# A change to a kernel

A Trainium2 kernel in raw Bass. Each change is traced through the code before it is run; then its result is given, and at the end why.

## The inputs

The reference program's inputs, by name, type and shape:

~~~text
r_dense: float32 [2048, 13]
r_sparse_idx: int32 [2048, 26]
L0_rec_emb_tables: float32 [26, 12500, 64]
L0_rec_dw1: float32 [13, 64]
L0_rec_db1: float32 [64]
L0_rec_dw2: float32 [64, 64]
L0_rec_db2: float32 [64]
L0_rec_ow1: float32 [2079, 512]
L0_rec_ob1: float32 [512]
L0_rec_ow2: float32 [512, 256]
L0_rec_ob2: float32 [256]
L0_rec_ow3: float32 [256, 128]
L0_rec_ob3: float32 [128]
L0_rec_ow4: float32 [128, 1]
L0_rec_ob4: float32 [1]
~~~

## The kernel

This version passes the check below.

~~~python
from contextlib import ExitStack
import numpy as np
import concourse.bass as bass
from concourse import mybir
F32 = mybir.dt.float32
I32 = mybir.dt.int32
U32 = mybir.dt.uint32
U8 = mybir.dt.uint8
ALU = mybir.AluOpType
ACT = mybir.ActivationFunctionType
P = 128
GROUPS = [(0, 4), (4, 8), (8, 12), (12, 13)]
SP_TILES = [2, 4, 5, 7, 8, 10, 12, 13, 15]
ROW_TILES = SP_TILES
SP_ROWS = 32
BATCHES = [(0, 4), (4, 8), (8, 12), (12, 14), (14, 15), (15, 16)]
LAST = BATCHES[-1][0]
LAST_GROUPS = [(0, 4), (4, 8), (8, 10), (10, 12), (12, 13)]
def kernel_body(
    nc: bass.Bass,
    dense_t: bass.AP,
    idx: bass.AP,
    first: bass.AP,
    row_idx: bass.AP,
    table: bass.AP,
    dw1: bass.AP,
    dw2: bass.AP,
    ow1: bass.AP,
    ow1_pairs: bass.AP,
    ow2: bass.AP,
    ow3: bass.AP,
    ow4: bass.AP,
    biases: bass.AP,
    ident: bass.AP,
    out: bass.AP,
    V: int,
):
    ND, B = dense_t.shape
    D = dw1.shape[1]
    H1, H2, H3 = ow1.shape[1], ow2.shape[1], ow3.shape[1]
    TILES = B // P
    ROW_BYTES = 4 * D
    NF = idx.shape[2]
    NP = NF // 2
    SLOTS = NF + 1
    NDELTA = (SLOTS - 1) // 2
    NPAIR = SLOTS * NDELTA
    QUAD = 32
    PC = 3
    PR = ow1_pairs.shape[0] // PC
    M1, M2 = H1 // P, H2 // P
    CHUNK = 512
    RING = 4
    NG = len(GROUPS)
    N = max(b - a for a, b in BATCHES) * P
    SETS = P // QUAD
    HALF = QUAD // 2
    GCOLS = SETS * SLOTS
    assert PR * PC >= NPAIR + 1 and PR <= P and 2 * D == P and H3 == P and H1 == CHUNK and GROUPS[-1][1] == NP
    assert TILES == BATCHES[-1][1] == 16
    with ExitStack() as ctx:
        def sb(name, shape, dt=F32):
            return ctx.enter_context(nc.sbuf_tensor(name, shape, dt))
        def psum(name, shape):
            return ctx.enter_context(nc.psum_tensor(name, shape, F32))
        def sem(name):
            return ctx.enter_context(nc.semaphore(name))
        tr_ps = psum("tr_ps", [P, 2, CHUNK])
        gram_ps = psum("gram_ps", [P, SETS, CHUNK])
        l1_ps = [psum(f"l1_ps{i}", [P, CHUNK]) for i in range(2)]
        first_sb = sb("first_sb", [P, 2, NF], I32)
        idx_raw = sb("idx_raw", [P, TILES, NF], I32)
        wrap = sb("wrap", [P, TILES, NF])
        idx_f = sb("idx_f", [P, TILES, NF])
        rows = sb("rows", [P, TILES, NF], U32)
        row_raw = sb("row_raw", [len(ROW_TILES), P], I32)
        row_wrap = sb("row_wrap", [len(ROW_TILES), P])
        row_f = sb("row_f", [len(ROW_TILES), P])
        row_n = sb("row_n", [len(ROW_TILES), P])
        row_of = sb("row_of", [len(ROW_TILES), P], I32)
        row_pair = sb("row_pair", [P, len(ROW_TILES), 2 * D])
        emb = sb("emb", [P, RING, NP, 2 * D])
        feat = [sb(f"feat{i}", [P, NP, P]) for i in range(2)]
        slots = [sb(f"slots{i}", [P, HALF, SETS, QUAD]) for i in range(2)]
        gram_c = sb("gram_c", [P, QUAD, SLOTS])
        gram_b = [sb(f"gram_b{i}", [P, SLOTS + NDELTA, QUAD]) for i in range(2)]
        pairs_b = [sb(f"pairs_b{i}", [P, PC * PR]) for i in range(2)]
        pairs = [sb(f"pairs{i}", [PR, PC, P]) for i in range(2)]
        dense_sb = sb("dense_sb", [ND, B])
        dense_h = sb("dense_h", [D, B])
        dense_e = sb("dense_e", [D, B])
        dw1_sb = sb("dw1_sb", [ND, D])
        dw2_sb = sb("dw2_sb", [D, D])
        w1_sb = sb("w1_sb", [P, NP, H1])
        w1d_sb = sb("w1d_sb", [D, H1])
        w1p_sb = sb("w1p_sb", [PR, PC, H1])
        w2_sb = sb("w2_sb", [P, M1, H2])
        w3_sb = sb("w3_sb", [P, M2, H3])
        w4_sb = sb("w4_sb", [P, 1])
        bias_sb = sb("bias_sb", [P, 6])
        ident_sb = sb("ident_sb", [P, P])
        h1 = [sb(f"h1_{i}", [P, H1]) for i in range(2)]
        h1t = [sb(f"h1t{i}", [P, M1, N]) for i in range(2)]
        h2 = sb("h2", [P, M2, N])
        h3 = sb("h3", [P, N])
        y = sb("y", [1, B])
        OB2, OB3, DB1, DB2, OB4 = 0, M2, M2 + 1, M2 + 2, M2 + 3
        first_in = sem("first_in")
        idx_in = sem("idx_in")
        dense_w_in = sem("dense_w_in")
        ident_in = sem("ident_in")
        w1_in = [sem(f"w1_in{n}") for n in range(NG)]
        w1x_in = sem("w1x_in")
        w234_in = sem("w234_in")
        gathered = [[sem(f"gathered{r}_{n}") for n in range(NG)] for r in range(RING)]
        row_gathered = [sem(f"row_gathered{i}") for i in range(len(ROW_TILES))]
        row_idx_in = sem("row_idx_in")
        row_step = sem("row_step")
        last_gathered = [sem(f"last_gathered{i}") for i in range(2)]
        out_stored = sem("out_stored")
        idx_step = sem("idx_step")
        rows_in = sem("rows_in")
        consts_in = sem("consts_in")
        dense1_done = sem("dense1_done")
        dense2_done = sem("dense2_done")
        dense_h_ready = sem("dense_h_ready")
        dense_e_ready = sem("dense_e_ready")
        transposed = sem("transposed")
        feat_act = sem("feat_act")
        feat_dve = sem("feat_dve")
        dense_slot = sem("dense_slot")
        slots_act = sem("slots_act")
        slots_dve = sem("slots_dve")
        gram_done = sem("gram_done")
        gram_act = sem("gram_act")
        gram_dve = sem("gram_dve")
        gram_turned = sem("gram_turned")
        gram_ext = sem("gram_ext")
        pairs_picked = sem("pairs_picked")
        pairs_turned = sem("pairs_turned")
        pairs_in = sem("pairs_in")
        l1_done = sem("l1_done")
        h1_ready = sem("h1_ready")
        h1_turned = sem("h1_turned")
        h1t_ready = sem("h1t_ready")
        l2_done = sem("l2_done")
        l3_done = sem("l3_done")
        l4_done = sem("l4_done")
        upper_out = sem("upper_out")
        last_picked = sem("last_picked")
        last_ext = sem("last_ext")
        last_l1 = sem("last_l1")
        last_h1 = sem("last_h1")
        last_l2 = sem("last_l2")
        last_h2 = sem("last_h2")
        last_l3 = sem("last_l3")
        last_h3 = sem("last_h3")
        last_l4 = sem("last_l4")
        last_y = sem("last_y")
        table_bytes = table.bitcast(U8).rearrange("(o v) d -> o (v d)", o=1)
        w1_dram = ow1[D:D + NP * P, :].rearrange("(k p) n -> p k n", p=P)
        def row_numbers(engine, first, count):
            i, p = divmod(first, P)
            return nc.values_load_multi_w_load_instructions(
                row_of[i:i + 1, p:p + count], engines=[engine], min_val=0, max_val=(NF * V - 1) * ROW_BYTES,
                skip_runtime_bounds_check_because="DVE clamps every row number")[1]
        block = ctx.enter_context(nc.Block())
        def end_stage(t):
            if 4 <= t < 12:
                return divmod(t - 4, 4)
            return {12: (2, 0), 13: (2, 2), 14: (3, 2)}.get(t)
        def mid_stages(t):
            return {13: [(2, 1)], 14: [(2, 3), (3, 0), (3, 1)]}.get(t, [])
        def groups(t):
            return LAST_GROUPS if t == LAST else GROUPS
        def out_count(stage):
            return 4 * stage[0] + stage[1] + 1
        def upper_ps(b, s):
            if b == 3 and s < 2:
                return gram_ps[:, 2 + s, :]
            if b == 4:
                return l1_ps[0][:] if s == 1 else gram_ps[:, 3, :]
            return tr_ps[:, 1, :]
        def last_ps(s):
            return l1_ps[0][:] if s == 1 else tr_ps[:, 0 if s == 2 else 1, :]
        def upper_cols(b):
            return (BATCHES[b][1] - BATCHES[b][0]) * P
        @block.sync
        def _(sp):
            sp.dma_start(first_sb[:], first).then_inc(first_in, 16)
            sp.dma_start(ident_sb[:], ident).then_inc(ident_in, 16)
            for n, (a, b) in enumerate(GROUPS):
                sp.dma_start(w1_sb[:, a:b, :], w1_dram[:, a:b, :]).then_inc(w1_in[n], 16)
            sp.dma_start(w1d_sb[:], ow1[0:D, :]).then_inc(w1x_in, 16)
            sp.dma_start(w1p_sb[:], ow1_pairs.rearrange("(c r) n -> r c n", r=PR)).then_inc(w1x_in, 16)
            sp.wait_ge(row_step, 4)
            for i in range(len(SP_TILES)):
                for p in range(0, P, SP_ROWS):
                    r = row_numbers(mybir.EngineType.SP, i * P + p, SP_ROWS)
                    for k in range(SP_ROWS):
                        sp.dma_start(row_pair[p + k:p + k + 1, i, D:2 * D].bitcast(U8),
                                     table_bytes[:, bass.ds(r[k], ROW_BYTES)]).then_inc(row_gathered[i], 16)
            for b, (a, e) in enumerate(BATCHES):
                if a == LAST:
                    sp.wait_ge(last_y, 1)
                else:
                    sp.wait_ge(upper_out, 4 * b + 4)
                sp.dma_start(out[a * P:e * P, :].rearrange("b o -> o b"), y[:, a * P:e * P]).then_inc(out_stored, 16)
            sp.wait_ge(out_stored, 16 * len(BATCHES))
        @block.gpsimd
        def _(pool):
            for t in range(TILES):
                pool.wait_ge(rows_in, min(t, 1) + 1)
                if t >= 1:
                    pool.wait_ge(transposed, (t - 1) * NG + 1)
                for n, (a, b) in enumerate(GROUPS):
                    by_row = n == NG - 1 and t in ROW_TILES
                    for c in range(2 * a, 2 * b - by_row):
                        home = row_pair[:, ROW_TILES.index(t)] if by_row else emb[:, t % RING, c // 2]
                        pool.indirect_dma_start(
                            out=home[:, c % 2 * D:(c % 2 + 1) * D], out_offset=None, in_=table,
                            in_offset=bass.IndirectOffsetOnAxis(ap=rows[:, t, c:c + 1], axis=0),
                        ).then_inc(last_gathered[(c // 2 - a) // 2] if t == LAST and n == 2 else gathered[t % RING][n], 16)
        @block.vector
        def _(dve):
            step = 0
            for a, b in ((0, 1), (1, TILES)):
                if a == 0:
                    dve.wait_ge(first_in, 16)
                    r = first_sb[:, 1:2, :]
                else:
                    dve.wait_ge(idx_in, 16)
                    r = idx_raw[:, a:b, :]
                w, f = wrap[:, a:b, :], idx_f[:, a:b, :]
                base = first_sb[:, 0:1, :].to_broadcast([P, b - a, NF])
                nc.vector.tensor_scalar(w, r, 0.0, float(V), ALU.is_lt, ALU.mult).then_inc(idx_step, 1)
                dve.wait_ge(idx_step, step + 1)
                nc.vector.scalar_tensor_tensor(out=f, in0=r, scalar=float(-V), in1=w,
                                               op0=ALU.max, op1=ALU.add).then_inc(idx_step, 1)
                dve.wait_ge(idx_step, step + 2)
                nc.vector.scalar_tensor_tensor(out=rows[:, a:b, :], in0=f, scalar=float(V - 1), in1=base,
                                               op0=ALU.min, op1=ALU.add).then_inc(rows_in, 1)
                step += 2
            dve.wait_ge(row_idx_in, 16)
            nc.vector.tensor_scalar(row_wrap[:], row_raw[:], 0.0, float(V), ALU.is_lt, ALU.mult).then_inc(row_step, 1)
            dve.wait_ge(row_step, 1)
            nc.vector.scalar_tensor_tensor(out=row_f[:], in0=row_raw[:], scalar=float(-V), in1=row_wrap[:],
                                           op0=ALU.max, op1=ALU.add).then_inc(row_step, 1)
            dve.wait_ge(row_step, 2)
            nc.vector.tensor_scalar(row_n[:], row_f[:], float(V - 1), float((NF - 1) * V),
                                    ALU.min, ALU.add).then_inc(row_step, 1)
            dve.wait_ge(row_step, 3)
            nc.vector.tensor_single_scalar(row_of[:], row_n[:], float(ROW_BYTES), ALU.mult).then_inc(row_step, 1)
            for i in range(2):
                nc.vector.memset(slots[i][:, :, :, SLOTS:QUAD], 0.0).then_inc(consts_in, 1)
                nc.vector.memset(pairs_b[i][:, NPAIR:NPAIR + 1], 1.0).then_inc(consts_in, 1)
                nc.vector.memset(pairs_b[i][:, NPAIR + 1:PC * PR], 0.0).then_inc(consts_in, 1)
            dve.wait_ge(dense_w_in, 4 * 16)
            def evac_features(t, n):
                a, b = groups(t)[n]
                src = tr_ps[:, n % 2, 0:(b - a) * P].rearrange("p (k c) -> p k c", c=P)
                dve.wait_ge(transposed, t * NG + n + 1)
                nc.vector.tensor_copy(feat[t % 2][:, a:b, :], src).then_inc(feat_dve, 1)
            def group_slots(t, n):
                a, b = groups(t)[n]
                dve.wait_ge(transposed, t * NG + n + 1)
                for half, base in ((0, a), (1, NP + a)):
                    src = tr_ps[half * D:(half + 1) * D, n % 2, 0:(b - a) * P].rearrange(
                        "p (k c h j) -> p h j c k", k=b - a, h=2, j=HALF)
                    for h in range(2):
                        last = nc.vector.tensor_copy(slots[t % 2][h * D:(h + 1) * D, :, :, base:base + b - a], src[:, h])
                last.then_inc(slots_dve, 1)
            def pairs_copy(t):
                dve.wait_ge(pairs_turned, t + 1)
                nc.vector.tensor_copy(pairs[t % 2][:], tr_ps[0:PR, 0, 0:PC * P].rearrange(
                    "p (c b) -> p c b", b=P)).then_inc(pairs_in, 1)
            def hidden1_turn(t):
                dve.wait_ge(h1_turned, t + 1)
                b = sum(t >= e for _, e in BATCHES)
                c = (t - BATCHES[b][0]) * P
                nc.vector.tensor_copy(h1t[b % 2][:, :, c:c + P],
                                      l1_ps[t % 2][:].rearrange("p (m b) -> p m b", b=P)).then_inc(h1t_ready, 1)
            def gram_copies(t, half):
                dve.wait_ge(gram_done, 2 * t + half + 1)
                if half == 0 and t >= 1:
                    dve.wait_ge(gram_turned, t)
                for q in (2, 3):
                    rows_q = slice(q * QUAD, (q + 1) * QUAD)
                    src = gram_ps[rows_q, :, 0:SETS * GCOLS].rearrange(
                        "p (h k) (r c g) -> p h k r c g", h=2, r=SETS, c=SETS)[:, :, :, :, q, :]
                    dst = gram_c[rows_q].rearrange("p (h w k r) g -> p h w k r g", h=2, w=2, k=2)[:, :, half]
                    last = nc.vector.tensor_copy(dst, src)
                last.then_inc(gram_dve, 1)
            def turn_gram(t):
                dve.wait_ge(gram_act, 2 * t + 2)
                dve.wait_ge(gram_dve, 2 * t + 2)
                if t >= 2:
                    dve.wait_ge(pairs_picked, t - 1)
                nc.vector.transpose(gram_b[t % 2][:, 0:SLOTS, :],
                                    gram_c[:].rearrange("p i g -> p g i")).then_inc(gram_turned, 1)
            def hidden2(b):
                n = upper_cols(b)
                dve.wait_ge(l2_done, 2 * b + 2)
                nc.vector.tensor_scalar(h2[:, 1, 0:n], upper_ps(b, 1)[:, 0:n], bias_sb[:, OB2 + 1:OB2 + 2], 0.0,
                                        ALU.add, ALU.max).then_inc(upper_out, 1)
            def turn_last_gram():
                dve.wait_ge(gram_done, 2 * LAST + 1)
                src = gram_ps[:, 0:2, :].rearrange("p k (j g) -> p g (k j)", g=QUAD)[:, 0:SLOTS, :]
                nc.vector.transpose(gram_b[LAST % 2][:, 0:SLOTS, :], src).then_inc(gram_turned, 1)
            def pick_high_pairs():
                g = gram_b[LAST % 2]
                dve.wait_ge(gram_turned, LAST + 1)
                nc.vector.tensor_copy(g[:, SLOTS:SLOTS + NDELTA, SLOTS - NDELTA:SLOTS],
                                      g[:, 0:NDELTA, SLOTS - NDELTA:SLOTS]).then_inc(last_ext, 1)
                dve.wait_ge(last_ext, 1)
                flat = g[:].rearrange("p g f -> p (g f)")
                n = NDELTA + 1
                src = bass.AP(tensor=flat.tensor, offset=flat.offset + QUAD + n * (QUAD + 1),
                              ap=[flat.ap[0], [QUAD + 1, SLOTS - n], [QUAD, NDELTA]])
                nc.vector.tensor_copy(pairs_b[LAST % 2][:, n * NDELTA:NPAIR].rearrange("p (s d) -> p s d", d=NDELTA),
                                      src).then_inc(last_picked, 1)
            def last_hidden2():
                dve.wait_ge(last_l2, 2)
                nc.vector.tensor_scalar(h2[:, 1, 0:P], last_ps(1)[:, 0:P], bias_sb[:, OB2 + 1:OB2 + 2], 0.0,
                                        ALU.add, ALU.max).then_inc(last_h2, 1)
            for t in range(LAST):
                if t >= 1:
                    gram_copies(t - 1, 0)
                    if end_stage(t - 1) and end_stage(t - 1)[1] == 1:
                        hidden2(end_stage(t - 1)[0])
                    gram_copies(t - 1, 1)
                    turn_gram(t - 1)
                    pairs_copy(t - 1)
                evac_features(t, 1)
                group_slots(t, 1)
                if t >= 1:
                    hidden1_turn(t - 1)
                for b, s in mid_stages(t):
                    if s == 1:
                        hidden2(b)
                evac_features(t, 3)
                group_slots(t, 3)
            gram_copies(14, 0)
            gram_copies(14, 1)
            turn_gram(14)
            pairs_copy(14)
            evac_features(15, 1)
            group_slots(15, 1)
            hidden1_turn(14)
            hidden2(4)
            evac_features(15, 3)
            group_slots(15, 3)
            group_slots(15, 4)
            evac_features(15, 4)
            turn_last_gram()
            pick_high_pairs()
            pairs_copy(15)
            last_hidden2()
        @block.scalar
        def _(act):
            act.dma_start(idx_raw[:], idx).then_inc(idx_in, 16)
            act.dma_start(bias_sb[:], biases).then_inc(dense_w_in, 16)
            act.dma_start(dense_sb[:], dense_t).then_inc(dense_w_in, 16)
            act.dma_start(dw1_sb[:], dw1).then_inc(dense_w_in, 16)
            act.dma_start(dw2_sb[:], dw2).then_inc(dense_w_in, 16)
            act.dma_start(row_raw[:], row_idx).then_inc(row_idx_in, 16)
            act.wait_ge(dense_w_in, 4 * 16)
            for c in range(B // CHUNK):
                cols = slice(c * CHUNK, (c + 1) * CHUNK)
                act.wait_ge(dense1_done, c + 1)
                nc.scalar.activation(dense_h[:, cols], gram_ps[0:D, c, :], ACT.Relu,
                                     bias=bias_sb[0:D, DB1:DB1 + 1]).then_inc(dense_h_ready, 1)
            for c in range(B // CHUNK):
                cols = slice(c * CHUNK, (c + 1) * CHUNK)
                act.wait_ge(dense2_done, c + 1)
                nc.scalar.activation(dense_e[:, cols], gram_ps[0:D, c, :], ACT.Relu,
                                     bias=bias_sb[0:D, DB2:DB2 + 1]).then_inc(dense_e_ready, 1)
            act.wait_ge(dense_e_ready, B // CHUNK)
            def evac_features(t, n):
                a, b = groups(t)[n]
                src = tr_ps[:, n % 2, 0:(b - a) * P].rearrange("p (k c) -> p k c", c=P)
                act.wait_ge(transposed, t * NG + n + 1)
                nc.scalar.copy(feat[t % 2][:, a:b, :], src).then_inc(feat_act, 1)
            def group_slots(t, n):
                a, b = groups(t)[n]
                for half, base in ((0, a), (1, NP + a)):
                    src = tr_ps[half * D:(half + 1) * D, n % 2, 0:(b - a) * P].rearrange(
                        "p (k c h j) -> p h j c k", k=b - a, h=2, j=HALF)
                    for h in range(2):
                        last = nc.scalar.copy(slots[t % 2][h * D:(h + 1) * D, :, :, base:base + b - a], src[:, h])
                last.then_inc(slots_act, 1)
            def gram_copies(t, half):
                act.wait_ge(gram_done, 2 * t + half + 1)
                if half == 0 and t >= 1:
                    act.wait_ge(gram_turned, t)
                for q in (0, 1):
                    rows_q = slice(q * QUAD, (q + 1) * QUAD)
                    src = gram_ps[rows_q, :, 0:SETS * GCOLS].rearrange(
                        "p (h k) (r c g) -> p h k r c g", h=2, r=SETS, c=SETS)[:, :, :, :, q, :]
                    dst = gram_c[rows_q].rearrange("p (h w k r) g -> p h w k r g", h=2, w=2, k=2)[:, :, half]
                    last = nc.scalar.copy(dst, src)
                last.then_inc(gram_act, 1)
            def pick_pairs(t):
                act.wait_ge(gram_turned, t + 1)
                g = gram_b[t % 2]
                nc.scalar.copy(g[:, SLOTS:SLOTS + NDELTA, SLOTS - NDELTA:SLOTS],
                               g[:, 0:NDELTA, SLOTS - NDELTA:SLOTS]).then_inc(gram_ext, 1)
                act.wait_ge(gram_ext, t + 1)
                flat = g[:].rearrange("p g f -> p (g f)")
                src = bass.AP(tensor=flat.tensor, offset=flat.offset + QUAD,
                              ap=[flat.ap[0], [QUAD + 1, SLOTS], [QUAD, NDELTA]])
                nc.scalar.copy(pairs_b[t % 2][:, 0:NPAIR].rearrange("p (s d) -> p s d", d=NDELTA), src).then_inc(
                    pairs_picked, 1)
            def hidden1(t):
                act.wait_ge(l1_done, t + 1)
                nc.scalar.activation(h1[t % 2][:], l1_ps[t % 2][:], ACT.Relu).then_inc(h1_ready, 1)
            def hidden2(b):
                n = upper_cols(b)
                act.wait_ge(l2_done, 2 * b + 1)
                nc.scalar.activation(h2[:, 0, 0:n], upper_ps(b, 0)[:, 0:n], ACT.Relu,
                                     bias=bias_sb[:, OB2:OB2 + 1]).then_inc(upper_out, 1)
            def hidden3(b):
                n = upper_cols(b)
                act.wait_ge(l3_done, b + 1)
                nc.scalar.activation(h3[:, 0:n], upper_ps(b, 2)[:, 0:n], ACT.Relu,
                                     bias=bias_sb[:, OB3:OB3 + 1]).then_inc(upper_out, 1)
            def result(b):
                n, c = upper_cols(b), BATCHES[b][0] * P
                act.wait_ge(l4_done, b + 1)
                nc.scalar.activation(y[0:1, c:c + n], upper_ps(b, 3)[0:1, 0:n], ACT.Identity,
                                     bias=bias_sb[0:1, OB4:OB4 + 1]).then_inc(upper_out, 1)
            def dense_slots(t):
                src = dense_e[:, t * P:(t + 1) * P].rearrange("p (c h j) -> p h j c", h=2, j=HALF)
                for h in range(2):
                    last = nc.scalar.copy(slots[t % 2][h * D:(h + 1) * D, :, :, NF], src[:, h])
                last.then_inc(dense_slot, 1)
            def upper_act(b, s):
                if s == 0:
                    hidden2(b)
                elif s == 2:
                    hidden3(b)
                elif s == 3:
                    result(b)
            def pick_low_pairs():
                act.wait_ge(gram_turned, LAST + 1)
                flat = gram_b[LAST % 2][:].rearrange("p g f -> p (g f)")
                n = NDELTA + 1
                src = bass.AP(tensor=flat.tensor, offset=flat.offset + QUAD,
                              ap=[flat.ap[0], [QUAD + 1, n], [QUAD, NDELTA]])
                nc.scalar.copy(pairs_b[LAST % 2][:, 0:n * NDELTA].rearrange("p (s d) -> p s d", d=NDELTA),
                               src).then_inc(last_picked, 1)
            def last_hidden1(part):
                m = slice(2 * part, 2 * part + 2)
                act.wait_ge(last_l1, part + 1)
                src = (l1_ps[LAST % 2][:, 0:2 * P], gram_ps[:, 2, 0:2 * P])[part].rearrange("p (m b) -> p m b", b=P)
                nc.scalar.activation(h1t[1][:, m, 0:P], src, ACT.Relu).then_inc(last_h1, 1)
            def last_hidden2():
                act.wait_ge(last_l2, 1)
                nc.scalar.activation(h2[:, 0, 0:P], last_ps(0)[:, 0:P], ACT.Relu,
                                     bias=bias_sb[:, OB2:OB2 + 1]).then_inc(last_h2, 1)
            def last_hidden3():
                act.wait_ge(last_l3, 1)
                nc.scalar.activation(h3[:, 0:P], last_ps(2)[:, 0:P], ACT.Relu,
                                     bias=bias_sb[:, OB3:OB3 + 1]).then_inc(last_h3, 1)
            def last_result():
                act.wait_ge(last_l4, 1)
                nc.scalar.activation(y[0:1, LAST * P:B], last_ps(3)[0:1, 0:P], ACT.Identity,
                                     bias=bias_sb[0:1, OB4:OB4 + 1]).then_inc(last_y, 1)
            for t in range(LAST):
                if t >= 1:
                    gram_copies(t - 1, 0)
                    if end_stage(t - 1):
                        upper_act(*end_stage(t - 1))
                    gram_copies(t - 1, 1)
                evac_features(t, 0)
                group_slots(t, 0)
                if t >= 1:
                    pick_pairs(t - 1)
                    hidden1(t - 1)
                dense_slots(t)
                if t == 0:
                    act.dma_start(w2_sb[:], ow2.rearrange("(k p) n -> p k n", p=P)).then_inc(w234_in, 16)
                    act.dma_start(w3_sb[:], ow3.rearrange("(k p) n -> p k n", p=P)).then_inc(w234_in, 16)
                    act.dma_start(w4_sb[:], ow4).then_inc(w234_in, 16)
                for stage in mid_stages(t):
                    upper_act(*stage)
                evac_features(t, 2)
                group_slots(t, 2)
            gram_copies(14, 0)
            hidden3(3)
            gram_copies(14, 1)
            result(3)
            evac_features(15, 0)
            group_slots(15, 0)
            pick_pairs(14)
            hidden1(14)
            dense_slots(15)
            hidden2(4)
            evac_features(15, 2)
            group_slots(15, 2)
            hidden3(4)
            result(4)
            pick_low_pairs()
            last_hidden1(0)
            last_hidden1(1)
            last_hidden2()
            last_hidden3()
            last_result()
        @block.tensor
        def _(pe):
            pe.addr_align(256, offset=34)
            pe.wait_ge(dense_w_in, 4 * 16)
            for c in range(B // CHUNK):
                nc.tensor.matmul(gram_ps[0:D, c, :], dw1_sb[:], dense_sb[:, c * CHUNK:(c + 1) * CHUNK],
                                 start=True, stop=True).then_inc(dense1_done, 1)
            for c in range(B // CHUNK):
                pe.wait_ge(dense_h_ready, c + 1)
                nc.tensor.matmul(gram_ps[0:D, c, :], dw2_sb[:], dense_h[:, c * CHUNK:(c + 1) * CHUNK],
                                 start=True, stop=True).then_inc(dense2_done, 1)
            pe.wait_ge(ident_in, 16)
            pe.wait_ge(consts_in, 6)
            pe.wait_ge(dense_e_ready, B // CHUNK)
            def transposes(t, n):
                a, b = GROUPS[n]
                if 2 * t + n // 2 > 0:
                    pe.wait_ge((slots_act, slots_dve)[n % 2], 2 * t + n // 2)
                if n == 1 and t >= 1 and end_stage(t - 1):
                    pe.wait_ge(upper_out, out_count(end_stage(t - 1)))
                if n == 2 and t >= 1:
                    pe.wait_ge(pairs_in, t)
                if n == 3 and mid_stages(t):
                    pe.wait_ge(upper_out, out_count(mid_stages(t)[0]))
                fewer = [u for u in ROW_TILES if u % RING == t % RING and u <= t and n == NG - 1]
                pe.wait_ge(gathered[t % RING][n], (t // RING + 1) * 32 * (b - a) - 16 * len(fewer))
                if t in fewer:
                    pe.wait_ge(row_gathered[ROW_TILES.index(t)], 16 * P)
                for k in range(a, b):
                    home = row_pair[:, ROW_TILES.index(t), :] if t in fewer else emb[:, t % RING, k, :]
                    last = nc.tensor.transpose(tr_ps[:, n % 2, (k - a) * P:(k - a + 1) * P], home, ident_sb[:])
                last.then_inc(transposed, 1)
            def last_transposes(n):
                a, b = LAST_GROUPS[n]
                if n in (2, 3):
                    pe.wait_ge(last_gathered[n - 2], 32 * (b - a))
                else:
                    pe.wait_ge(gathered[LAST % RING][3], (LAST // RING + 1) * 32 - 16 * len(
                        [u for u in ROW_TILES if u % RING == LAST % RING]))
                    pe.wait_ge(row_gathered[ROW_TILES.index(LAST)], 16 * P)
                for k in range(a, b):
                    home = row_pair[:, ROW_TILES.index(LAST), :] if n == 4 else emb[:, LAST % RING, k, :]
                    last = nc.tensor.transpose(tr_ps[:, n % 2, (k - a) * P:(k - a + 1) * P], home, ident_sb[:])
                last.then_inc(transposed, 1)
            def turn_pairs(t, evacuated):
                pe.wait_ge(slots_act, evacuated)
                if t == LAST:
                    pe.wait_ge(feat_dve, 2 * LAST + 3)
                    pe.wait_ge(last_picked, 2)
                else:
                    pe.wait_ge(pairs_picked, t + 1)
                for c in range(PC):
                    mm = nc.tensor.transpose(tr_ps[0:PR, 0, c * P:(c + 1) * P],
                                             pairs_b[t % 2][:, c * PR:(c + 1) * PR], ident_sb[:])
                mm.then_inc(pairs_turned, 1)
            def gram(t, half):
                if half == 0:
                    pe.wait_ge(dense_slot, t + 1)
                    pe.wait_ge(slots_act, 2 * t + 2)
                    pe.wait_ge(slots_dve, 2 * t + 2)
                    if t == 14:
                        pe.wait_ge(upper_out, out_count((3, 1)))
                if 2 * t + half > 0:
                    pe.wait_ge(gram_act, 2 * t + half)
                    pe.wait_ge(gram_dve, 2 * t + half)
                for j in range(half * HALF // 2, (half + 1) * HALF // 2):
                    for h in range(2):
                        x = slots[t % 2][h * D:(h + 1) * D, j]
                        bank, r = 2 * h + j // SETS % 2, j % SETS
                        mm = nc.tensor.matmul(gram_ps[:, bank, r * GCOLS:(r + 1) * GCOLS],
                                              x.rearrange("p c f -> p (c f)"), x[:, :, 0:SLOTS],
                                              start=True, stop=True)
                mm.then_inc(gram_done, 1)
            def features1(t, a, b):
                for n in range(a, b):
                    if n == 0:
                        if t == 0:
                            pe.wait_ge(w1x_in, 32)
                            for w in w1_in:
                                pe.wait_ge(w, 16)
                        if t >= 2:
                            pe.wait_ge(h1t_ready, t - 1)
                        nc.tensor.matmul(l1_ps[t % 2][:], dense_e[:, t * P:(t + 1) * P], w1d_sb[:],
                                         start=True, stop=False)
                    else:
                        if n in (1, 9):
                            pe.wait_ge(feat_act, 2 * t + 1 + n // 9)
                        if n in (5, 13):
                            pe.wait_ge(feat_dve, 2 * t + 1 + n // 13)
                        nc.tensor.matmul(l1_ps[t % 2][:], feat[t % 2][:, n - 1, :], w1_sb[:, n - 1, :],
                                         start=False, stop=False)
            def pairs1(t):
                pe.wait_ge(pairs_in, t + 1)
                for c in range(PC):
                    mm = nc.tensor.matmul(l1_ps[t % 2][:], pairs[t % 2][:, c, :], w1p_sb[:, c, :],
                                          start=False, stop=c == PC - 1)
                mm.then_inc(l1_done, 1)
            def turn_hidden1(t):
                pe.wait_ge(h1_ready, t + 1)
                for m in range(M1):
                    mm = nc.tensor.transpose(l1_ps[t % 2][:, m * P:(m + 1) * P], h1[t % 2][:, m * P:(m + 1) * P],
                                             ident_sb[:])
                mm.then_inc(h1_turned, 1)
            def upper(b, s, evacuated):
                n = upper_cols(b)
                pe.wait_ge(slots_dve, evacuated)
                if b + s > 0 and (b, s) not in ((3, 1), (4, 1)):
                    pe.wait_ge(upper_out, 4 * b + s)
                if (b, s) == (3, 0):
                    pe.wait_ge(gram_act, 2 * 13 + 2)
                    pe.wait_ge(gram_dve, 2 * 13 + 2)
                if s == 0:
                    pe.wait_ge(h1t_ready, BATCHES[b][1])
                    if b == 0:
                        pe.wait_ge(w234_in, 48)
                if s in (0, 1):
                    for k in range(M1):
                        mm = nc.tensor.matmul(upper_ps(b, s)[:, 0:n], w2_sb[:, k, s * P:(s + 1) * P], h1t[b % 2][:, k, 0:n],
                                              start=(k == 0), stop=(k == M1 - 1))
                    mm.then_inc(l2_done, 1)
                elif s == 2:
                    for k in range(M2):
                        mm = nc.tensor.matmul(upper_ps(b, s)[:, 0:n], w3_sb[:, k, :], h2[:, k, 0:n],
                                              start=(k == 0), stop=(k == M2 - 1))
                    mm.then_inc(l3_done, 1)
                else:
                    nc.tensor.matmul(upper_ps(b, s)[0:1, 0:n], w4_sb[:], h3[:, 0:n], start=True, stop=True).then_inc(l4_done, 1)
            def last_gram():
                pe.wait_ge(slots_dve, 2 * LAST + 3)
                for j in range(HALF):
                    for c in range(SETS):
                        for h in range(2):
                            x = slots[LAST % 2][h * D:(h + 1) * D, j, c]
                            mm = nc.tensor.matmul(gram_ps[c * QUAD:(c + 1) * QUAD, h, j * QUAD:j * QUAD + SLOTS],
                                                  x, x[:, 0:SLOTS], start=True, stop=True)
                mm.then_inc(gram_done, 1)
            def last_l1_ps(m):
                return (l1_ps[LAST % 2][:], gram_ps[:, 2, :])[m // 2][:, m % 2 * P:(m % 2 + 1) * P]
            def last_features1(a, b):
                for n in range(a, b):
                    if n == 0:
                        pe.wait_ge(h1t_ready, LAST - 1)
                        pe.wait_ge(gram_act, 2 * LAST)
                        pe.wait_ge(gram_dve, 2 * LAST)
                        w, x = w1d_sb[:], dense_e[:, LAST * P:B]
                    else:
                        if n in (1, 9):
                            pe.wait_ge(feat_act, 2 * LAST + 1 + n // 9)
                        if n in (5, 11, 13):
                            pe.wait_ge(feat_dve, 2 * LAST + 1 + n // 11 + n // 13)
                        w, x = w1_sb[:, n - 1, :], feat[LAST % 2][:, n - 1, :]
                    for m in range(M1):
                        nc.tensor.matmul(last_l1_ps(m), w[:, m * P:(m + 1) * P], x,
                                         start=(n == 0 and m % 2 == 0), stop=False)
            def last_pairs1():
                pe.wait_ge(pairs_in, LAST + 1)
                for m in range(M1):
                    for c in range(PC):
                        mm = nc.tensor.matmul(last_l1_ps(m), w1p_sb[:, c, m * P:(m + 1) * P],
                                              pairs[LAST % 2][:, c, :], start=False, stop=c == PC - 1 and m % 2 == 1)
                    if m % 2 == 1:
                        mm.then_inc(last_l1, 1)
            def last_layer2():
                for part in range(2):
                    pe.wait_ge(last_h1, part + 1)
                    for s in range(M2):
                        for k in (2 * part, 2 * part + 1):
                            mm = nc.tensor.matmul(last_ps(s)[:, 0:P], w2_sb[:, k, s * P:(s + 1) * P],
                                                  h1t[1][:, k, 0:P], start=(k == 0), stop=(k == M1 - 1))
                        if part == 1:
                            mm.then_inc(last_l2, 1)
            def last_layer3():
                pe.wait_ge(last_h2, 2)
                for k in range(M2):
                    mm = nc.tensor.matmul(last_ps(2)[:, 0:P], w3_sb[:, k, :], h2[:, k, 0:P],
                                          start=(k == 0), stop=(k == M2 - 1))
                mm.then_inc(last_l3, 1)
            def last_layer4():
                pe.wait_ge(last_h3, 1)
                nc.tensor.matmul(last_ps(3)[0:1, 0:P], w4_sb[:], h3[:, 0:P], start=True, stop=True).then_inc(last_l4, 1)
            for t in range(LAST):
                if t >= 1:
                    gram(t - 1, 1)
                transposes(t, 0)
                features1(t, 0, 5)
                if t >= 1:
                    turn_pairs(t - 1, 2 * t + 1)
                    pairs1(t - 1)
                transposes(t, 1)
                if t >= 1:
                    turn_hidden1(t - 1)
                features1(t, 5, 9)
                for stage in mid_stages(t):
                    upper(*stage, 2 * t + 1)
                transposes(t, 2)
                transposes(t, 3)
                features1(t, 9, 14)
                gram(t, 0)
                if end_stage(t):
                    upper(*end_stage(t), 2 * t + 2)
            gram(14, 1)
            upper(3, 3, 30)
            transposes(15, 0)
            last_features1(0, 5)
            turn_pairs(14, 31)
            pairs1(14)
            pe.wait_ge(upper_out, 16)
            transposes(15, 1)
            turn_hidden1(14)
            last_features1(5, 9)
            upper(4, 0, 31)
            upper(4, 1, 31)
            pe.wait_ge(pairs_in, 15)
            last_transposes(2)
            last_features1(9, 11)
            pe.wait_ge(dense_slot, LAST + 1)
            pe.wait_ge(slots_act, 2 * LAST + 2)
            last_transposes(3)
            upper(4, 2, 31)
            last_transposes(4)
            upper(4, 3, 31)
            last_features1(11, 12)
            last_gram()
            last_features1(12, 14)
            turn_pairs(15, 32)
            last_pairs1()
            last_layer2()
            last_layer3()
            last_layer4()
def pair_rows(slots, deltas, emb_of_slot):
    n = len(emb_of_slot)
    number = {}
    for f in range(n):
        for g in range(f + 1, n):
            number[f, g] = len(number)
    order = []
    for s in range(slots):
        for d in range(1, deltas + 1):
            f, g = emb_of_slot[s], emb_of_slot[(s + d) % slots]
            order.append(number[min(f, g), max(f, g)])
    return order
def kernel(**inputs):
    import numpy as _np
    import concourse.bacc as _bacc
    from concourse import mybir as _mybir
    from concourse.bass_utils import run_bass_kernel_spmd as _run
    x = {k.removeprefix("L0_rec_"): _np.asarray(v) for k, v in inputs.items()}
    NF, V, D = x["emb_tables"].shape
    B = x["r_dense"].shape[0]
    NP, SLOTS = NF // 2, NF + 1
    tiles = B // P
    idx = x["r_sparse_idx"].reshape(tiles, P, NF).transpose(1, 0, 2)
    emb_of_slot = [2 * k + 1 for k in range(NP)] + [2 * k + 2 for k in range(NP)] + [0]
    ow1_pairs = _np.zeros((3 * 118, x["ow1"].shape[1]), _np.float32)
    ow1_pairs[0:351] = x["ow1"][SLOTS * D:][_np.array(pair_rows(SLOTS, NF // 2, emb_of_slot))]
    ow1_pairs[351] = x["ob1"]
    biases = _np.zeros((P, 6), _np.float32)
    biases[:, 0:2] = x["ob2"].reshape(2, P).T
    biases[:, 2] = x["ob3"]
    biases[0:D, 3] = x["db1"]
    biases[0:D, 4] = x["db2"]
    biases[0, 5] = x["ob4"][0]
    base = _np.tile(_np.arange(NF, dtype=_np.int32) * V, (P, 1))
    arrays = {
        "dense_t_dram": x["r_dense"].T,
        "idx_dram": idx,
        "first_dram": _np.stack([base, idx[:, 0]], axis=1),
        "row_idx_dram": _np.stack([idx[:, t, NF - 1] for t in ROW_TILES]),
        "table_dram": x["emb_tables"].reshape(NF * V, D),
        "dw1_dram": x["dw1"],
        "dw2_dram": x["dw2"],
        "ow1_dram": x["ow1"],
        "ow1_pairs_dram": ow1_pairs,
        "ow2_dram": x["ow2"],
        "ow3_dram": x["ow3"],
        "ow4_dram": x["ow4"],
        "biases_dram": biases,
        "ident_dram": _np.eye(P, dtype=_np.float32),
    }
    arrays = {k: _np.ascontiguousarray(v) for k, v in arrays.items()}
    nc = _bacc.Bacc("TRN2", target_bir_lowering=False, num_devices=1)
    args = [nc.dram_tensor(k, a.shape, _mybir.dt.from_np(a.dtype), kind="ExternalInput").ap()
            for k, a in arrays.items()]
    args.append(nc.dram_tensor("out_dram", (B, 1), F32, kind="ExternalOutput").ap())
    kernel_body(nc, *args, V)
    r = _run(nc, [arrays], core_ids=[0])
    return r.results[0]["out_dram"]
~~~

## The check

Each version is built for the chip and then run in the instruction-level simulator with its race detector on. The run must end, and the outputs must be finite and agree with the reference within bounds. A version can fail by a data race, a semaphore race, a deadlock, NaN or inf, wrong values, a read of memory that it has not written, or a refusal by the build. The simulator fills memory that was never written with NaN and refuses most reads of bytes that still belong to an earlier tile. The race detector takes semaphore waits and drains, with what follows from them, as order. Queue order serves between TensorE's matmuls and transposes, except in the row-tile case below; on another engine it does not order a compute instruction's write after an earlier compute instruction's read, whatever the distance. It also counts as data races, when nothing orders them, two engines on one PSUM bank and 32-partition quadrant, reads included; two matmuls from different row tiles of one tiling mode into one bank and quadrant; and two Pool instructions in which different Q7 cores both read or both write the same 16 partitions, the cores being counted from each operand's start partition. A wait on an engine's compute instruction covers its earlier compute instructions. Most reads of SBUF or PSUM bytes last written under another tensor's name are refused, padding included.

## Change 1, to the kernel above

~~~diff
--- before.py
+++ after.py
@@ -15,6 +15,7 @@
 SP_ROWS = 32
 BATCHES = [(0, 4), (4, 8), (8, 12), (12, 14), (14, 15), (15, 16)]
 LAST = BATCHES[-1][0]
+LAST_BY_FOUR = 4
 LAST_GROUPS = [(0, 4), (4, 8), (8, 10), (10, 12), (12, 13)]
 def kernel_body(
     nc: bass.Bass,
@@ -147,7 +148,11 @@
         l3_done = sem("l3_done")
         l4_done = sem("l4_done")
         upper_out = sem("upper_out")
-        last_picked = sem("last_picked")
+        last_four = sem("last_four")
+        last_moved = sem("last_moved")
+        last_low = sem("last_low")
+        last_high = sem("last_high")
+        last_pairs_in = [sem(f"last_pairs_in{c}") for c in range(PC)]
         last_ext = sem("last_ext")
         last_l1 = sem("last_l1")
         last_h1 = sem("last_h1")
@@ -183,6 +188,15 @@
             return tr_ps[:, 1, :]
         def last_ps(s):
             return l1_ps[0][:] if s == 1 else tr_ps[:, 0 if s == 2 else 1, :]
+        def four_ps(h):
+            return (tr_ps[:, 1, :], l1_ps[0][:])[h]
+        def four_move(h, q):
+            rows_q = slice(q * QUAD, (q + 1) * QUAD)
+            src = four_ps(h)[rows_q, 0:LAST_BY_FOUR * GCOLS].rearrange("p (j c g) -> p j c g", c=SETS, g=SLOTS)[:, :, q, :]
+            dst = gram_ps[rows_q, h, 0:LAST_BY_FOUR * QUAD].rearrange("p (j g) -> p j g", g=QUAD)[:, :, 0:SLOTS]
+            return dst, src
+        def last_turned(c):
+            return (tr_ps[0:PR, 0, 0:P], tr_ps[0:PR, 1, 0:P], l1_ps[0][0:PR, 0:P])[c]
         def upper_cols(b):
             return (BATCHES[b][1] - BATCHES[b][0]) * P
         @block.sync
@@ -303,8 +317,22 @@
                 dve.wait_ge(l2_done, 2 * b + 2)
                 nc.vector.tensor_scalar(h2[:, 1, 0:n], upper_ps(b, 1)[:, 0:n], bias_sb[:, OB2 + 1:OB2 + 2], 0.0,
                                         ALU.add, ALU.max).then_inc(upper_out, 1)
+            def last_group_slots(n):
+                a, b = groups(LAST)[n]
+                dve.wait_ge(transposed, LAST * NG + n + 1)
+                src = tr_ps[0:D, n % 2, 0:(b - a) * P].rearrange("p (k c h j) -> p h j c k", k=b - a, h=2, j=HALF)
+                for h in range(2):
+                    last = nc.vector.tensor_copy(slots[LAST % 2][h * D:(h + 1) * D, :, :, a:b], src[:, h])
+                last.then_inc(slots_dve, 1)
+            def move_fours():
+                dve.wait_ge(last_four, 2)
+                for h in range(2):
+                    for q in (2, 3):
+                        last = nc.vector.tensor_copy(*four_move(h, q))
+                last.then_inc(last_moved, 1)
             def turn_last_gram():
                 dve.wait_ge(gram_done, 2 * LAST + 1)
+                dve.wait_ge(last_moved, 2)
                 src = gram_ps[:, 0:2, :].rearrange("p k (j g) -> p g (k j)", g=QUAD)[:, 0:SLOTS, :]
                 nc.vector.transpose(gram_b[LAST % 2][:, 0:SLOTS, :], src).then_inc(gram_turned, 1)
             def pick_high_pairs():
@@ -318,7 +346,10 @@
                 src = bass.AP(tensor=flat.tensor, offset=flat.offset + QUAD + n * (QUAD + 1),
                               ap=[flat.ap[0], [QUAD + 1, SLOTS - n], [QUAD, NDELTA]])
                 nc.vector.tensor_copy(pairs_b[LAST % 2][:, n * NDELTA:NPAIR].rearrange("p (s d) -> p s d", d=NDELTA),
-                                      src).then_inc(last_picked, 1)
+                                      src).then_inc(last_high, 1)
+            def last_pairs_copy(c):
+                dve.wait_ge(pairs_turned, LAST + 1 + c)
+                nc.vector.tensor_copy(pairs[LAST % 2][:, c, :], last_turned(c)).then_inc(last_pairs_in[c], 1)
             def last_hidden2():
                 dve.wait_ge(last_l2, 2)
                 nc.vector.tensor_scalar(h2[:, 1, 0:P], last_ps(1)[:, 0:P], bias_sb[:, OB2 + 1:OB2 + 2], 0.0,
@@ -350,11 +381,14 @@
             hidden2(4)
             evac_features(15, 3)
             group_slots(15, 3)
-            group_slots(15, 4)
+            last_group_slots(4)
+            dve.wait_ge(slots_act, 2 * LAST + 3)
             evac_features(15, 4)
+            move_fours()
             turn_last_gram()
             pick_high_pairs()
-            pairs_copy(15)
+            last_pairs_copy(0)
+            last_pairs_copy(2)
             last_hidden2()
         @block.scalar
         def _(act):
@@ -441,6 +475,19 @@
                     hidden3(b)
                 elif s == 3:
                     result(b)
+            def last_group_slots(n):
+                a, b = groups(LAST)[n]
+                act.wait_ge(transposed, LAST * NG + n + 1)
+                src = tr_ps[D:2 * D, n % 2, 0:(b - a) * P].rearrange("p (k c h j) -> p h j c k", k=b - a, h=2, j=HALF)
+                for h in range(2):
+                    last = nc.scalar.copy(slots[LAST % 2][h * D:(h + 1) * D, :, :, NP + a:NP + b], src[:, h])
+                last.then_inc(slots_act, 1)
+            def move_fours():
+                act.wait_ge(last_four, 2)
+                for h in range(2):
+                    for q in (0, 1):
+                        last = nc.scalar.copy(*four_move(h, q))
+                last.then_inc(last_moved, 1)
             def pick_low_pairs():
                 act.wait_ge(gram_turned, LAST + 1)
                 flat = gram_b[LAST % 2][:].rearrange("p g f -> p (g f)")
@@ -448,7 +495,10 @@
                 src = bass.AP(tensor=flat.tensor, offset=flat.offset + QUAD,
                               ap=[flat.ap[0], [QUAD + 1, n], [QUAD, NDELTA]])
                 nc.scalar.copy(pairs_b[LAST % 2][:, 0:n * NDELTA].rearrange("p (s d) -> p s d", d=NDELTA),
-                               src).then_inc(last_picked, 1)
+                               src).then_inc(last_low, 1)
+            def last_pairs_copy(c):
+                act.wait_ge(pairs_turned, LAST + 1 + c)
+                nc.scalar.copy(pairs[LAST % 2][:, c, :], last_turned(c)).then_inc(last_pairs_in[c], 1)
             def last_hidden1(part):
                 m = slice(2 * part, 2 * part + 2)
                 act.wait_ge(last_l1, part + 1)
@@ -499,10 +549,13 @@
             evac_features(15, 2)
             group_slots(15, 2)
             hidden3(4)
-            result(4)
+            last_group_slots(4)
+            move_fours()
             pick_low_pairs()
+            last_pairs_copy(1)
             last_hidden1(0)
             last_hidden1(1)
+            result(4)
             last_hidden2()
             last_hidden3()
             last_result()
@@ -552,11 +605,7 @@
                 last.then_inc(transposed, 1)
             def turn_pairs(t, evacuated):
                 pe.wait_ge(slots_act, evacuated)
-                if t == LAST:
-                    pe.wait_ge(feat_dve, 2 * LAST + 3)
-                    pe.wait_ge(last_picked, 2)
-                else:
-                    pe.wait_ge(pairs_picked, t + 1)
+                pe.wait_ge(pairs_picked, t + 1)
                 for c in range(PC):
                     mm = nc.tensor.transpose(tr_ps[0:PR, 0, c * P:(c + 1) * P],
                                              pairs_b[t % 2][:, c * PR:(c + 1) * PR], ident_sb[:])
@@ -634,14 +683,32 @@
                 else:
                     nc.tensor.matmul(upper_ps(b, s)[0:1, 0:n], w4_sb[:], h3[:, 0:n], start=True, stop=True).then_inc(l4_done, 1)
             def last_gram():
+                pe.wait_ge(slots_act, 2 * LAST + 3)
                 pe.wait_ge(slots_dve, 2 * LAST + 3)
-                for j in range(HALF):
+                pe.wait_ge(feat_dve, 2 * LAST + 2)
+                for j in range(LAST_BY_FOUR):
+                    for h in range(2):
+                        x = slots[LAST % 2][h * D:(h + 1) * D, j]
+                        mm = nc.tensor.matmul(four_ps(h)[:, j * GCOLS:(j + 1) * GCOLS],
+                                              x.rearrange("p c f -> p (c f)"), x[:, :, 0:SLOTS],
+                                              start=True, stop=True)
+                        if j == LAST_BY_FOUR - 1:
+                            mm.then_inc(last_four, 1)
+                for j in range(LAST_BY_FOUR, HALF):
                     for c in range(SETS):
                         for h in range(2):
                             x = slots[LAST % 2][h * D:(h + 1) * D, j, c]
                             mm = nc.tensor.matmul(gram_ps[c * QUAD:(c + 1) * QUAD, h, j * QUAD:j * QUAD + SLOTS],
                                                   x, x[:, 0:SLOTS], start=True, stop=True)
                 mm.then_inc(gram_done, 1)
+            def turn_last_pairs():
+                pe.wait_ge(feat_dve, 2 * LAST + 3)
+                pe.wait_ge(last_low, 1)
+                for c in range(PC):
+                    if c == 1:
+                        pe.wait_ge(last_high, 1)
+                    nc.tensor.transpose(last_turned(c), pairs_b[LAST % 2][:, c * PR:(c + 1) * PR],
+                                        ident_sb[:]).then_inc(pairs_turned, 1)
             def last_l1_ps(m):
                 return (l1_ps[LAST % 2][:], gram_ps[:, 2, :])[m // 2][:, m % 2 * P:(m % 2 + 1) * P]
             def last_features1(a, b):
@@ -661,13 +728,13 @@
                         nc.tensor.matmul(last_l1_ps(m), w[:, m * P:(m + 1) * P], x,
                                          start=(n == 0 and m % 2 == 0), stop=False)
             def last_pairs1():
-                pe.wait_ge(pairs_in, LAST + 1)
-                for m in range(M1):
-                    for c in range(PC):
+                for c in range(PC):
+                    pe.wait_ge(last_pairs_in[c], 1)
+                    for m in range(M1):
                         mm = nc.tensor.matmul(last_l1_ps(m), w1p_sb[:, c, m * P:(m + 1) * P],
                                               pairs[LAST % 2][:, c, :], start=False, stop=c == PC - 1 and m % 2 == 1)
-                    if m % 2 == 1:
-                        mm.then_inc(last_l1, 1)
+                        if c == PC - 1 and m % 2 == 1:
+                            mm.then_inc(last_l1, 1)
             def last_layer2():
                 for part in range(2):
                     pe.wait_ge(last_h1, part + 1)
@@ -726,12 +793,12 @@
             last_transposes(3)
             upper(4, 2, 31)
             last_transposes(4)
-            upper(4, 3, 31)
             last_features1(11, 12)
             last_gram()
             last_features1(12, 14)
-            turn_pairs(15, 32)
+            turn_last_pairs()
             last_pairs1()
+            upper(4, 3, 31)
             last_layer2()
             last_layer3()
             last_layer4()
~~~

### Trace

**1. The hunks in order.**
- `LAST_BY_FOUR = 4`, a constant.
- `last_picked` goes; `last_four`, `last_moved`, `last_low`, `last_high`, `last_pairs_in[0..2]` come.
- `four_ps(h)`: tr_ps bank 1 or `l1_ps[0]`. `four_move`: copies from there into `gram_ps` bank h. `last_turned(c)`: tr_ps bank 0, tr_ps bank 1, `l1_ps[0]`.
- DVE `last_group_slots`, `move_fours`; `turn_last_gram` gains `last_moved >= 2`.
- DVE `pick_high_pairs` increments `last_high`; new `last_pairs_copy`.
- DVE tail: new order, with `slots_act >= 33` before `evac_features(15, 4)`.
- ACT `last_group_slots`, `move_fours`.
- ACT `pick_low_pairs` increments `last_low`; new `last_pairs_copy`.
- ACT tail: `result(4)` moves behind `last_hidden1(1)`.
- PE `turn_pairs` loses the LAST branch.
- PE `last_gram`: j 0..3 as full-width matmuls into `four_ps`; new `turn_last_pairs`.
- PE `last_pairs1`: c becomes the outer loop.
- PE tail: `upper(4, 3, 31)` moves behind `last_pairs1`.

**2. Counts.** D = 64, NP = 13, SLOTS = 27, GCOLS = 108. `slots_act` is 32 after `group_slots(15, 2)` and 33 after the new copy. `slots_dve` reaches 33 at group 4. `feat_dve` is 32 after `evac_features(15, 3)` and 33 after group 4. `transposed` for group 4 is 65 = 60+4+1. `pairs_turned` is 15 after tile 14, then 16, 17, 18, matching `LAST + 1 + c`. All waits are reachable.

**3. Split of group 4 on tr_ps bank 0.** DVE reads partitions 0:64 and ACT reads 64:128, which are different quadrants. They write slot columns 12 and 25. `evac_features(15, 4)` reads all 128 partitions, behind `dve.wait_ge(slots_act, 33)`. That line keeps it off ACT's quadrants. The next PE write to bank 0, `last_turned(0)`, follows `feat_dve >= 33`.

**4. Are the targets of the new matmuls free?** For tr_ps bank 1, the last readers are DVE's group 3 copies, covered by `slots_dve >= 33`. For `l1_ps[0]`, the last reader is DVE `hidden2(4)`, earlier on DVE than that increment, so it is covered too. ACT's `hidden1(14)` is covered by `slots_act >= 33`. The width is 4·108 = 432 ≤ 512. h = 0 and h = 1 are different row tiles and go to different banks. Every matmul has `start=True`; the Trainium skill, "PSUM — Partial Sum Buffer", states that this clears bits and leaves data, so columns of earlier j survive.

**5. Layout of `four_move`.** The output partition is (c, f), and the column is (j, c', g). Taking quadrant q with c' = q gives the diagonal block for sample (c = q, h, j). The old small matmul wrote this block to `gram_ps[q*32:(q+1)*32, h, j*32:j*32+27]`. `dst` is the same place. Both sides have shape [32, 4, 27] in fp32, and PSUM is legal for ACT and DVE. Values match.

**6. When do the moves run?** `last_four` is incremented at j = 3, once for h = 0 and once for h = 1, so it reaches 2 after the eighth matmul of `last_gram`. Both `move_fours` wait only for `last_four >= 2`:

`act.wait_ge(last_four, 2)`, then writes `gram_ps[0:32, 0]`, `gram_ps[32:64, 0]`, `gram_ps[0:32, 1]`, `gram_ps[32:64, 1]`, columns 0:123.

`dve.wait_ge(last_four, 2)`, then the same for partitions 64:96 and 96:128.

Between ACT and DVE the quadrants are disjoint, on the source and on the destination.

**7. What does PE do meanwhile?** Directly after the eighth matmul, with no wait, it runs `for j in range(LAST_BY_FOUR, HALF)`:
- First trip, j = 4, c = 0, h = 0: writes `gram_ps[0:32, 0, 128:155]`.
- Middle trip, j = 9, c = 2, h = 1: writes `gram_ps[64:96, 1, 288:315]`.
- Last trip, j = 15, c = 3, h = 1: writes `gram_ps[96:128, 1, 480:507]`, then `gram_done` reaches 31.

These 96 matmuls cover banks 0 and 1 of `gram_ps` in all four quadrants.

**8. Does anything order the moves against those 96 matmuls?** There are two ways to order them.
- PE after the moves would need a wait on `last_moved` inside `last_gram`. The only wait on `last_moved` is in DVE's `turn_last_gram`.
- The moves after PE would need `gram_done >= 31` before them. On ACT, the waits before `move_fours` are `transposed >= 65` and `last_four >= 2`; its last `gram_done` wait was 30, in `gram_copies(14, 1)`. On DVE, `gram_done >= 31` stands in `turn_last_gram`, after `move_fours()`. The `slots_act >= 33` wait carries only `transposed >= 65`.

So ACT's write to `gram_ps[0:32, 0, 0:123]` and PE's write to `gram_ps[0:32, 0, 128:155]` are unordered. The columns differ, but the bank and quadrant are the same. The PSUM page of the Trainium skill states that a different address in the same bank and quadrant still collides, and the check counts two engines there as a data race. The same holds for all eight copies. No semaphore chain exists on any schedule, so the fault is certain once the tail is reached.

**9. `turn_last_gram` and the pair transposes.** The DVE transpose waits for `gram_done >= 31` and `last_moved >= 2`, one increment from each engine, so all writers are done. `turn_last_pairs` waits for `last_low`, which follows `gram_turned >= 16` and therefore both moves; tr_ps bank 1 and `l1_ps[0]` are free. Chunk 0 spans columns 0:118, inside the low range 0:182. Chunks 1 and 2 reach into 182:351 and follow `last_high`. Columns 351:354 come from the memsets.

**10. Pair copies.** DVE reads tr_ps bank 0 at 16, ACT reads bank 1 at 17, DVE reads `l1_ps[0]` at 18. Each transpose writes its own bank, so no reader shares a bank with a running write. `last_layer2` overwrites tr_ps bank 1 and `l1_ps[0]` after `last_pairs1` has waited for all three `last_pairs_in`.

**11. `last_pairs1` reordered.** All matmuls have `start=False`. For c = 2, m = 1 is the final write to `l1_ps[1]` and raises `last_l1` to 1; m = 3 is the final write to `gram_ps` bank 2 and raises it to 2. ACT reads `l1_ps[1]` while PE writes another bank. The sums hold the same terms.

**12. The moved `upper(4, 3)` and `result(4)`.** PE waits for `upper_out >= 19`, which `hidden3(4)` delivers. It writes `gram_ps` bank 3, last read by `hidden3(4)` itself. `result(4)` gives 20, which SP awaits. `last_hidden3` overwrites `h3` after `last_l3`, later on PE than the read in `upper(4, 3)`. On deadlock: ACT's `last_group_slots(4)` needs `last_transposes(4)`, which precedes `last_gram`; `result(4)` needs `l4_done >= 5`, whose matmul needs nothing later on ACT. No cycle forms.

**13. Weighing.** Counts, layouts and the reordered tail close in steps 2 to 5 and 9 to 12. No operand breaks a build rule named in the Trainium skill; whether the builder accepts a PSUM-to-PSUM copy is not printed. Step 8 leaves ACT and DVE writes into `gram_ps` banks 0 and 1 unordered with PE's matmuls for j = 4..15 in the same quadrants. The run should stop there with a PSUM bank conflict, reported as a data race.

Verdict before the run: it fails with a data race (chance of passing: 5 in 100).

### Result

The version failed with a data race.

~~~text
PsumBankConflict: PSUM bank conflict (core 0): DVE WRITE(gram_ps) and the earlier PE WRITE(gram_ps) both use PSUM bank 2, partitions 64-95, and nothing orders them: the earlier instruction is PE instruction #1179 and engine DVE is only synchronized with PE instructions through #1166.
Prior Instruction I-7477 :  PE Matmult out=[dt.float32@gram_ps_set+131232:[[2048, 32], [1, 27]]] in=[dt.float32@slots1_set+704:[[2048, 64], [1, 27]], dt.float32@slots1_set+704:[[2048, 64], [1, 32]]] start_tensor_calc=True stop_tensor_calc=True tile_size=(64, 32) tile_position=(0, 64) 
Current Instruction I-5312 : DVE TensorCopy wait:S[last_four]>=2 out=[dt.float32@gram_ps_set+131072:[[2048, 32], [32, 4], [1, 27]]] in=[dt.float32@tr_ps_set+66102:[[1024, 32], [108, 4], [1, 27]]] 
~~~

## Trying a fix

Step 8 found it. PE #1166 is the eighth full-width matmul; #1179, thirteen later, is j = 5, c = 2, h = 0 (column 160). A repair can order the pair; a PE wait on `last_moved` before j = 4 keeps `last_four` as the moves' start.

~~~diff
--- before.py
+++ after.py
@@ -695,4 +695,5 @@
                         if j == LAST_BY_FOUR - 1:
                             mm.then_inc(last_four, 1)
+                pe.wait_ge(last_moved, 2)
                 for j in range(LAST_BY_FOUR, HALF):
                     for c in range(SETS):
~~~

Both engines' last copies increment `last_moved`, so count 2 puts all eight copies before the 96 matmuls in both banks. No cycle forms: the moves need `last_four`, group 4 and earlier work, all ahead of the new wait on PE. Later `start=True` matmuls leave the moved data in place. The remaining risk is a second fault in the reordered tail, whose counts and bank readers recount cleanly, so passing is likely. Chance of passing: 90 in 100.

The patched version passed the check.

The pass confirms that the one added wait closes the race and that no second fault lay behind it in the simulator; the patched version was not run on a chip. The patch cures the fault. It gives up the overlap of the copies with the 96 matmuls: PE now waits for the copies. Both `move_fours` could instead wait for `gram_done >= 31`, giving up the early start at `last_four`; that was not run.

## Why change 1 failed

The rule comes from the message and from the Trainium skill, "PSUM — Partial Sum Buffer": two engines on one bank and quadrant collide even at different columns, while different quadrants are clean. The original kernel had no mover; its only DVE access to those banks once `last_gram` had begun, in `turn_last_gram`, stood behind `gram_done >= 31`.

By that page a chip would raise `PSUM_COLLISION` and mostly drop the colliding copy when the two overlap (not run).

The trace in hindsight. Step 8 decided it. Its example pair was ACT against j = 4, c = 0; the message reports a DVE copy instead, which "The same holds for all eight copies" covers. The doubt of step 13 about unprinted builder behaviour is settled: the build accepted the PSUM-to-PSUM `TensorCopy` I-5312. The failing run stopped before the accesses of steps 9 to 11 and before the moved `upper(4, 3)` and `result(4)` of step 12; the patched version leaves those functions unchanged and ran through them without a fault.

To carry over. When a change adds a ScalarE or VectorE access to PSUM that waits on a semaphore raised in the middle of a matmul sequence, list the bank and quadrant of every later matmul up to the next TensorE wait that covers that access. Disjoint columns do not separate them; a different bank, a different quadrant or a wait that orders the two does.
